# A change to a kernel

A Trainium2 kernel in raw Bass. Each change is traced through the code before it is run; then its result is given, and at the end why.

## The inputs

From the reference program:

~~~python
kernel_name = 'mk_adj_resnorm_d2_adj_r2_215f1f'
_drawn_inputs = setup_inputs
def setup_inputs(seed: int=0):
    np.random.seed(seed)
    _w = jnp.asarray
    def _rec_inputs():
        import jax
        import jax.numpy as jnp
        _gk = jax.random.key(seed)
        x = -0.000929 + 1 * jax.random.normal(jax.random.fold_in(_gk, 1), (4096, 128), jnp.float32)
        _w = (1.0 + jnp.arange(4096, dtype=jnp.float32)) ** (-0.5)
        _w = _w / _w.mean()
        _pij = jnp.clip(0.000488281 * _w[:, None] * _w[None, :], 0.0, 1.0)
        _a = jax.random.uniform(jax.random.fold_in(_gk, 2), (4096, 4096)) < _pij
        _a = jnp.logical_or(_a, jnp.eye(4096, dtype=bool))
        _af = _a.astype(jnp.float32)
        adj = _af
        return (x, adj)
    x, adj = _rec_inputs()
    def _L0_gnn_setup():
        import jax, jax.numpy as jnp
        import numpy as np
        N = 4096
        D = 128
        EDGE_P = 0.005
        key = jax.random.key(seed)
        kx, ka, kb = jax.random.split(key, 3)
        x = jax.random.normal(kx, (N, D), dtype=jnp.float32)
        adj = (jax.random.uniform(ka, (N, N)) < EDGE_P).astype(jnp.float32)
        adj = jnp.maximum(adj, jnp.eye(N, dtype=jnp.float32))
        beta = jax.random.uniform(kb, (1,), dtype=jnp.float32)
        return {'x': x, 'adj': adj, 'beta': beta}
    _L0_gnn_all = _L0_gnn_setup()
    _L0_gnn_in = {k: v for k, v in _L0_gnn_all.items() if k in ('beta',)}
    del _L0_gnn_all
    def _L1_gnn_setup():
        import jax, jax.numpy as jnp
        import numpy as np
        N = 5000
        IN_C = 128
        OUT_C = 128
        key = jax.random.key(seed)
        k1, k2, k3 = jax.random.split(key, 3)
        x = jax.random.normal(k1, (N, IN_C), dtype=jnp.float32)
        edge_index = jax.random.uniform(k2, (N, N), dtype=jnp.float32)
        limit = float(np.sqrt(6.0 / (IN_C + OUT_C)))
        weight = jax.random.uniform(k3, (IN_C, OUT_C), dtype=jnp.float32, minval=-limit, maxval=limit)
        return {'x': x, 'edge_index': edge_index, 'weight': weight}
    _L1_gnn_all = _L1_gnn_setup()
    _L1_gnn_in = {k: v for k, v in _L1_gnn_all.items() if k in ('weight',)}
    del _L1_gnn_all
    return {'x': x, 'adj': adj, 'L0_gnn_beta': _L0_gnn_in['beta'], 'L1_gnn_weight': _L1_gnn_in['weight']}
def setup_inputs(seed=0):
    import zlib
    import numpy as np
    out = dict(_drawn_inputs(seed))
    spreads = {}
    factors = {}
    for name, (base, spread) in spreads.items():
        noise = np.random.default_rng([zlib.crc32(name.encode()), seed]).standard_normal(out[name].shape)
        drawn = base * np.exp(spread * noise) if base else spread * noise
        out[name] = jnp.asarray(drawn.astype(out[name].dtype))
    for name, factor in factors.items():
        out[name] = (out[name] * factor).astype(out[name].dtype)
    return out
~~~

## The kernel

This version passes the check below. Parts that the changes do not touch are left out, as marked.

~~~python
from contextlib import ExitStack
import concourse.bass as bass
from concourse import mybir
F32 = mybir.dt.float32
F16 = mybir.dt.float16
BF16 = mybir.dt.bfloat16
U8 = mybir.dt.uint8
I32 = mybir.dt.int32
ALU = mybir.AluOpType
ACT = mybir.ActivationFunctionType
AX = mybir.AxisListType
RMAX = bass.bass_isa.ReduceOp.max
RADD = bass.bass_isa.ReduceOp.add
P = 128
EPS_LN = 1e-5
EPS_COS = 1e-7
def resnorm_graph_kernel(nc, x, adj, beta, weight, x1_dram, sup_dram, q_dram, out):
    N, D = x.shape
    BI = 512
    NB = N // BI
    IT = BI // P
    NT = N // P
    UT = 4
    NU = NT // UT
    WT = 2 * UT
    NW = NT // WT
    XC = 2 * D + 1
    ESC = 2.0 ** 15
    USC = 2.0 ** 15
    assert D == P and NB % 2 == 0 and NW > 1
    with ExitStack() as ctx:
        def sb(name, shape, dt):
            return ctx.enter_context(nc.sbuf_tensor(name, shape, dt))
        def sem(name):
            return ctx.enter_context(nc.semaphore(name))
        adjT = sb("adjT", [P, NB, NT, BI], U8)
        stage = sb("stage", [P, 2, IT, UT * P], F32)
        uT = sb("uT", [P, 2, N], F16)
        xaug = sb("xaug", [P, NT, XC], F16)
        E = sb("E", [P, UT, BI], F32)
        eh = sb("eh", [P, UT, BI], F16)
        el = sb("el", [P, UT, BI], F16)
# ... lines 43 to 45 left out
        sup32 = sb("sup32", [P, IT, D], F32)
# ... lines 47 to 50 left out
        sup2 = sb("sup2", [P, IT, 2, D], F16)
# ... lines 52 to 54 left out
        zeros = sb("zeros", [P, P], F16)
# ... lines 56 to 67 left out
        work = adjT[:, NB - 2, :, :].rearrange("p t i -> p (t i)").bitcast(F32).rearrange("p (t d) -> p t d", d=D)
        xsc = adjT[:, NB - 3, :, :].rearrange("p t i -> p (t i)").bitcast(F32).rearrange("p (t d) -> p t d", d=D)
        sup_all = uT[:, :, :].rearrange("p a (t d) -> p (a t) d", d=2 * D)
        adjb = E[:, :, :].rearrange("p a i -> p (a i)").bitcast(BF16).rearrange("p (s i) -> p s i", i=2 * BI)
        C_RMAX, C_QMAX, C_FRO, C_G0, C_G1, C_G2 = 0, 1, 2, 3, 4, 5
        C_PX, C_PF, C_XS, C_XI, C_SS, C_SI, C_B, C_BS, C_BB, C_T, C_T2 = range(6, 17)
        def col(c):
            return sc[:, c:c + 1]
        psum = ctx.enter_context(nc.psum_tensor("psum", [P, 8, 512], F32))
        S = [psum[:, b, :] for b in range(2)]
        T = [psum[:, 2 + b, :].bitcast(BF16).rearrange("p (t i) -> p t i", i=BI) for b in range(2)]
        O = [psum[:, 4 + b, :] for b in range(IT)]
        CB = [4, 0]
        x_in = sem("x_in")
        w_in = sem("w_in")
        beta_in = sem("beta_in")
# ... lines 84 to 100 left out
        slot_done = sem("slot_done")
        mask_filled = sem("mask_filled")
        mask_stored = sem("mask_stored")
        masked = sem("masked")
        hi_done = sem("hi_done")
        lo_done = sem("lo_done")
        pv_done = sem("pv_done")
        o_read = sem("o_read")
# ... lines 109 to 113 left out
        sup_hi = sem("sup_hi")
        sup_split = sem("sup_split")
        u_done = sem("u_done")
        sup_stored = sem("sup_stored")
        sup_in = sem("sup_in")
        adjb_v = sem("adjb_v")
        adjb_a = sem("adjb_a")
        agg_done = sem("agg_done")
        c_ready = sem("c_ready")
        c_read = sem("c_read")
        x1_in = [sem(f"x1_in{b}") for b in range(2)]
        y_done = sem("y_done")
        y_stored = sem("y_stored")
        adj_v = adj.rearrange("(b t p) (u c) -> b u p t c", p=P, t=IT, c=UT * P)
        x_v = x.rearrange("(b t p) d -> b p t d", p=P, t=IT)
        x1_v = x1_dram.rearrange("(b t p) d -> b p t d", p=P, t=IT)
        sup_v = sup_dram.rearrange("(b t p) d -> b p t d", p=P, t=IT)
        sup_l = sup_dram.rearrange("(t p) d -> p t d", p=P)
        q_v = q_dram.rearrange("a (t p) -> (a t) p", p=P)
        out_v = out.rearrange("(b t p) d -> b p t d", p=P, t=IT)
        block = ctx.enter_context(nc.Block())
        def slots_before(b):
            return b * (NT + 2) - 2
# ... lines 137 to 142 left out
        def bank_of(b, w, k):
            late = not (isinstance(b, int) and b == 0) and isinstance(w, int) and w == 0 and k >= UT + 2
            return (k + late) % 2
        def first(b, w):
            return isinstance(b, int) and b == 0 and isinstance(w, int) and w == 0
        @block.sync
        def _(sp):
            for c in range(4):
                s = slice(c * NT // 4, (c + 1) * NT // 4)
                sp.dma_start(xfull[:, s, :], x.rearrange("(t p) d -> p t d", p=P)[:, s, :]).then_inc(x_in, 16)
            sp.dma_start(w_sb[:, :], weight).then_inc(w_in, 16)
            sp.dma_start(col(C_B), beta.rearrange("(a b) -> a b", a=1).to_broadcast([P, 1])).then_inc(beta_in, 16)
            def load_unit(b, u, slot):
                sp.dma_start(stage[:, slot, :, :], adj_v[b, u, :, :, :]).then_inc(adj_in[slot], 16)
            def load_units(b, w):
                for s in range(2):
                    if not first(b, w):
                        sp.wait_ge(mask_filled, (b * NU + 2 * w + s - 1) * 2)
                    load_unit(b, 2 * w + s, s)
            def store_block(b):
                sp.wait_ge(x1_done, b + 1)
                sp.dma_start(x1_v[b], x1[:, :, :]).then_inc(x1_stored, 16)
                sp.wait_ge(sup_split, b + 1)
                sp.dma_start(sup_v[b], sup2[:, :, :, :].rearrange("p t a d -> p t (a d)")).then_inc(sup_stored, 16)
            def load_xres(b):
                sp.dma_start(xres[:, :, :], x_v[b]).then_inc(xres_in, 16)
            def load_q_row(b):
                if not isinstance(b, int) or b > 0:
                    sp.wait_ge(masked, NT * b)
                sp.dma_start(q_row[:, :], q_dram[0:1, bass.ds(b * BI, BI)].to_broadcast([P, BI])).then_inc(q_row_in, 16)
            load_xres(0)
            load_units(0, 0)
            sp.wait_ge(q_moved, 1)
            sp.dma_start(q_v, q_T[:, :]).then_inc(q_stored, 16)
            sp.wait_ge(q_stored, 16)
            load_q_row(0)
            with sp.Fori(1, NW) as w:
                load_units(0, w)
            with sp.Fori(1, NB) as b:
                load_units(b, 0)
                load_q_row(b)
                load_units(b, 1)
                store_block(b - 1)
                load_xres(b)
                with sp.Fori(2, NW) as w:
                    load_units(b, w)
            store_block(NB - 1)
            sp.wait_ge(slot_filled, slots_before(NB))
            sp.wait_ge(sup_stored, 16 * NB)
            sp.dma_start(sup_all, sup_l).then_inc(sup_in, 16)
            sp.wait_ge(x1_stored, 16 * NB)
            for r in range(NB):
                if r >= 2:
                    sp.wait_ge(y_stored, 16 * (r - 1))
                sp.dma_start(stage[:, r % 2, :, 0:D], x1_v[r]).then_inc(x1_in[r % 2], 16)
                if r >= 1:
                    sp.wait_ge(y_done, r)
                    sp.dma_start(out_v[r - 1], stage[:, (r - 1) % 2, :, 2 * D:3 * D]).then_inc(y_stored, 16)
            sp.wait_ge(y_done, NB)
            sp.dma_start(out_v[NB - 1], stage[:, (NB - 1) % 2, :, 2 * D:3 * D]).then_inc(y_stored, 16)
            sp.wait_ge(y_stored, 16 * NB)
        @block.gpsimd
        def _(pool):
            nc.gpsimd.memset(ident[:, :], 0.0).then_inc(consts, 1)
            nc.gpsimd.memset(zeros[:, :], 0.0).then_inc(consts, 1)
            nc.gpsimd.memset(xaug[:, :, D:D + 1], 1.0).then_inc(consts, 1)
            nc.gpsimd.memset(half_pow[:, :], -0.5).then_inc(consts, 1)
            pool.wait_ge(consts, 4)
# ... lines 211 to 228 left out
        def _(act):
# ... lines 230 to 237 left out
            def exp_tile(b, w, k):
                c = slot_of(b, w, k)
                n = b * NT + w * WT + k
                act.wait_ge(slot_filled, c + 1)
                act.wait_ge(scaled, (n + 1) * small + 1)
                if not (first(b, w) and k < UT):
                    act.wait_ge(lo_done, n - UT + 1)
                nc.scalar.activation(E[:, k % UT, :], S[bank_of(b, w, k)], ACT.Exp,
                                     bias=col(C_BB), scale=col(C_BS)).then_inc(slot_done, 1)
            def store_masks(b, w, k):
                p = (b * NT + w * WT + k) // 2 if isinstance(b, int) and isinstance(w, int) else b * (NT // 2) + w * UT + k // 2
                act.wait_ge(mask_filled, p + 1)
                nc.scalar.activation(adjT[:, b, bass.ds(w * WT + k, 2), :], T[(k // 2) % 2], ACT.Copy).then_inc(mask_stored, 1)
            def rows_T(b, slot):
                act.wait_ge(slot_filled, slot + 1)
                if not isinstance(b, int) or b > 0:
                    act.wait_ge(sup_split, b)
                nc.scalar.activation(x1T, S[0], ACT.Copy).then_inc(slot_done, 1)
            def sup_out(b, slot):
                act.wait_ge(slot_filled, slot + 1)
                nc.scalar.activation(sup32[:, :, :].rearrange("p t d -> p (t d)"), S[1], ACT.Copy,
                                     scale=col(C_SS)).then_inc(slot_done, 1)
            def step(b, w):
                for k in range(0, WT, 2):
                    store_masks(b, w, k)
                    exp_tile(b, w, k)
                    exp_tile(b, w, k + 1)
            step(0, 0)
            with act.Fori(1, NW) as w:
                step(0, w)
            with act.Fori(1, NB) as b:
                for k in range(0, UT + 2, 2):
                    store_masks(b, 0, k)
                    exp_tile(b, 0, k)
                    exp_tile(b, 0, k + 1)
                rows_T(b - 1, slots_before(b) + UT + 2)
                store_masks(b, 0, UT + 2)
                exp_tile(b, 0, UT + 2)
                exp_tile(b, 0, UT + 3)
                sup_out(b - 1, slots_before(b) + WT + 1)
                with act.Fori(1, NW) as w:
                    step(b, w)
            rows_T(NB - 1, slots_before(NB))
            sup_out(NB - 1, slots_before(NB) + 1)
            def widen(r, g):
                for s in (1, 3):
                    if not (r == 0 and isinstance(g, int)):
                        act.wait_ge(agg_done, r * NT + g * 4 + s - 3)
                    nc.scalar.activation(adjb[:, s, :].rearrange("p (b i) -> p b i", i=BI),
                                         adjT[:, 2 * r:2 * r + 2, g * 4 + s, :], ACT.Copy).then_inc(adjb_a, 1)
            act.wait_ge(lo_done, NB * NT)
            widen(0, 0)
            for r in range(NB // 2):
                with act.Fori(int(r == 0), NT // 4) as g:
                    widen(r, g)
        @block.vector
        def _(dve):
# ... lines 295 to 346 left out
            HB = BI // 2
# ... lines 348 to 370 left out
            def mask_tile(b, w, k):
                n = b * NT + w * WT + k
                with dve.If(small > 0):
                    add_small_term(b, w, k)
                p = b * (NT // 2) + w * UT + k // 2
                dve.wait_ge(slot_done, slot_of(b, w, k) + 1)
                dve.wait_ge(mask_stored, p + 1)
                nc.vector.scalar_tensor_tensor(out=E[:, k % UT, :], in0=E[:, k % UT, :], scalar=ESC,
                                               in1=adjT[:, b, w * WT + k, :], op0=ALU.mult,
                                               op1=ALU.mult).then_inc(masked, 1)
            def split_hi(n, k, fresh=False):
                dve.wait_ge(masked, n + 1)
                if not fresh:
                    dve.wait_ge(pv_done, n - UT + 1)
                nc.vector.tensor_copy(eh[:, k % UT, :], E[:, k % UT, :]).then_inc(hi_done, 1)
            def split_lo(n, k):
                dve.wait_ge(hi_done, n + 1)
                nc.vector.tensor_tensor(el[:, k % UT, :], E[:, k % UT, :], eh[:, k % UT, :],
                                        ALU.subtract).then_inc(lo_done, 1)
            def step(b, w, ks=range(WT)):
                for k in ks:
                    n = b * NT + w * WT + k
                    mask_tile(b, w, k)
                    if not (first(b, w) and k == 0):
                        split_lo(n - 1, k - 1)
                    split_hi(n, k, first(b, w) and k < UT)
            def layer_stats(src, o, base):
                for t in range(IT):
                    last = nc.vector.bn_stats(stats[:, o + t, :], src(t))
                last.then_inc(chain, 1)
                dve.wait_ge(chain, base + 1)
                s_ = slice(o, o + IT)
                nc.vector.tensor_tensor(tmp[:, 0, s_], stats[:, s_, 1], stats[:, s_, 4], ALU.add)
                nc.vector.tensor_tensor(tmp[:, 1, s_], stats[:, s_, 1], stats[:, s_, 4], ALU.subtract)
                nc.vector.tensor_tensor(tmp[:, 2, s_], stats[:, s_, 2], stats[:, s_, 5], ALU.add).then_inc(chain, 1)
                dve.wait_ge(chain, base + 2)
                nc.vector.tensor_scalar(tmp[:, 2, s_], tmp[:, 2, s_], 1.0 / D, EPS_LN, ALU.mult, ALU.add)
                nc.vector.scalar_tensor_tensor(out=tmp[:, 1, s_], in0=tmp[:, 1, s_], scalar=0.25, in1=tmp[:, 1, s_],
                                               op0=ALU.mult, op1=ALU.mult)
                nc.vector.tensor_scalar_mul(mean[:, s_], tmp[:, 0, s_], 0.5).then_inc(chain, 1)
                dve.wait_ge(chain, base + 3)
                nc.vector.tensor_tensor(rstd[:, s_], tmp[:, 1, s_], tmp[:, 2, s_], ALU.add).then_inc(stats_done, 1)
            def normalise(dst, src, o, done):
                dve.wait_ge(rstd_done, done)
                for t in range(IT):
                    last = nc.vector.tensor_scalar(dst(t), src(t), mean[:, o + t:o + t + 1],
                                                   rstd[:, o + t:o + t + 1], ALU.subtract, ALU.mult)
                return last
            def norm_rows(b):
                if not isinstance(b, int) or b > 0:
                    dve.wait_ge(x1_stored, 16 * b)
                normalise(lambda t: x1[:, t, :], lambda t: h[:, t, :], 0, b + 1).then_inc(x1_done, 1)
            def split_sup(b, slot):
                dve.wait_ge(slot_done, slot + 1)
                if not isinstance(b, int) or b > 0:
                    dve.wait_ge(sup_stored, 16 * b)
                nc.vector.tensor_copy(sup2[:, :, 0, :], sup32[:, :, :]).then_inc(sup_hi, 1)
                dve.wait_ge(sup_hi, b + 1)
                nc.vector.tensor_tensor(sup2[:, :, 1, :], sup32[:, :, :], sup2[:, :, 0, :],
                                        ALU.subtract).then_inc(sup_split, 1)
            def rows(b):
                dve.wait_ge(pv_done, (b + 1) * NT)
                dve.wait_ge(xres_in, 16 * (b + 1))
                nc.vector.reciprocal(rden[:, :], psum[:, 4:4 + IT, D]).then_inc(chain, 1)
                dve.wait_ge(chain, 6 * b + 1)
                nc.vector.tensor_scalar_mul(rden[:, :], rden[:, :], col(C_XI)).then_inc(chain, 1)
                dve.wait_ge(chain, 6 * b + 2)
                for t in range(IT):
                    last = nc.vector.scalar_tensor_tensor(out=h[:, t, :], in0=O[t][:, D + 1:XC], scalar=rden[:, t:t + 1],
                                                          in1=xres[:, t, :], op0=ALU.mult, op1=ALU.add)
                last.then_inc(chain, 1)
                dve.wait_ge(chain, 6 * b + 3)
                for t in range(IT):
                    last = nc.vector.scalar_tensor_tensor(out=h[:, t, :], in0=O[t][:, 0:D], scalar=rden[:, t:t + 1],
                                                          in1=h[:, t, :], op0=ALU.mult, op1=ALU.add)
                last.then_inc(o_read, 1)
                dve.wait_ge(o_read, b + 1)
                layer_stats(lambda t: h[:, t, :], 0, 6 * b + 3)
            step(0, 0)
            with dve.Fori(1, NW) as w:
                step(0, w)
            with dve.Fori(1, NB) as b:
                step(b, 0, range(UT))
                rows(b - 1)
                step(b, 0, range(UT, UT + 1))
                norm_rows(b - 1)
                step(b, 0, range(UT + 1, WT))
                step(b, 1, range(1))
                split_sup(b - 1, slots_before(b) + WT + 1)
                step(b, 1, range(1, WT))
                with dve.Fori(2, NW) as w:
                    step(b, w)
            split_lo(NB * NT - 1, UT - 1)
            rows(NB - 1)
            norm_rows(NB - 1)
            split_sup(NB - 1, slots_before(NB) + 1)
            def widen(r, g):
                for s in (0, 2):
                    if not (r == 0 and isinstance(g, int)):
                        dve.wait_ge(agg_done, r * NT + g * 4 + s - 3)
                    nc.vector.tensor_copy(adjb[:, s, :].rearrange("p (b i) -> p b i", i=BI),
                                          adjT[:, 2 * r:2 * r + 2, g * 4 + s, :]).then_inc(adjb_v, 1)
            def finish(r):
                half = (r // 2) % 2
                dve.wait_ge(c_ready, r // 2 + 1)
                dve.wait_ge(x1_in[r % 2], 16 * (r // 2 + 1))
                base = 6 * NB + 4 * r
                st = stage[:, r % 2, :, :]
                for part in range(2):
                    for t in range(IT):
                        i = (r % 2) * IT + t
                        c = psum[:, CB[half] + i // 2, (i % 2) * 256 + (1 - part) * D:(i % 2) * 256 + (2 - part) * D]
                        src = st[:, t, 0:D] if part == 0 else st[:, t, D:2 * D]
                        last = nc.vector.scalar_tensor_tensor(out=st[:, t, D:2 * D], in0=c, scalar=col(C_SI),
                                                              in1=src, op0=ALU.mult, op1=ALU.add)
                    if part == 0:
                        last.then_inc(chain, 1)
                        dve.wait_ge(chain, base + 1)
                last.then_inc(c_read, 1)
                dve.wait_ge(c_read, r + 1)
                o = IT * (r % 2)
                layer_stats(lambda t: st[:, t, D:2 * D], o, base + 1)
            def normalise_y(r):
                st = stage[:, r % 2, :, :]
                normalise(lambda t: st[:, t, 2 * D:3 * D], lambda t: st[:, t, D:2 * D], IT * (r % 2),
                          NB + r + 1).then_inc(y_done, 1)
            dve.wait_ge(lo_done, NB * NT)
            dve.wait_ge(hi_done, NB * NT)
            widen(0, 0)
            for r in range(NB // 2):
                with dve.Fori(int(r == 0), NT // 4) as g:
                    widen(r, g)
                if r >= 1:
                    finish(2 * r - 2)
                    finish(2 * r - 1)
                    normalise_y(2 * r - 2)
                    normalise_y(2 * r - 1)
            finish(NB - 2)
            finish(NB - 1)
            normalise_y(NB - 2)
            normalise_y(NB - 1)
        @block.tensor
        def _(pe):
            pe.wait_ge(consts, 5)
            for g in range(NT // 4):
                pe.wait_ge(u_done, g + 1)
                if g >= 4:
                    pe.wait_ge(uT_lo, g - 3)
# ... lines 519 to 526 left out
            def masks(b, w, k):
                p = b * (NT // 2) + w * UT + k // 2
                s = k // UT
                if not (first(b, w) and k < 4):
                    pe.wait_ge(mask_stored, p - 1)
                if k % UT == 0:
                    pe.wait_ge(adj_in[s], (b * NW + w + 1) * 16)
                for kk in (k, k + 1):
                    for t in range(IT):
                        c = kk % UT
                        src = stage[:, s, t, c * P:(c + 1) * P].bitcast(BF16)[:, 1::2]
                        last = nc.tensor.transpose(T[(k // 2) % 2][:, kk % 2, t * P:(t + 1) * P], src, identb[:, :])
                last.then_inc(mask_filled, 1)
            def wait_slot(c):
                if not isinstance(c, int) or c >= 2:
                    pe.wait_ge(slot_done, c - 1)
            def scores(b, w, k):
                c = slot_of(b, w, k)
                wait_slot(c)
                j = (w * WT + k) * P
                i = b * BI
                o = S[bank_of(b, w, k)]
                hj, lj = uT[:, 0, bass.ds(j, P)], uT[:, 1, bass.ds(j, P)]
                hi, li = uT[:, 0, bass.ds(i, BI)], uT[:, 1, bass.ds(i, BI)]
                nc.tensor.matmul(o, hj, hi, start=True, stop=False)
                nc.tensor.matmul(o, hj, li, start=False, stop=False)
                nc.tensor.matmul(o, lj, hi, start=False, stop=True).then_inc(slot_filled, 1)
            def weigh(n, jt, k, stop=False):
                pe.wait_ge(lo_done, n + 1)
                for t in range(IT):
                    nc.tensor.matmul(O[t][:, 0:D + 1], el[:, k % UT, t * P:(t + 1) * P], xaug[:, jt, 0:D + 1],
                                     start=False, stop=False)
                    last = nc.tensor.matmul(O[t][:, 0:XC], eh[:, k % UT, t * P:(t + 1) * P], xaug[:, jt, :],
                                            start=False, stop=stop and k == UT - 1)
                last.then_inc(pv_done, 1)
            def clear():
                for t in range(IT):
                    nc.tensor.matmul(O[t][:, 0:XC], zeros[:, :], xaug[:, 0, :], start=True, stop=False)
            def step(b, w, weigh_first=True, ks=range(WT), stop=False):
                for k in ks:
                    if k % 2 == 0:
                        masks(b, w, k)
                    scores(b, w, k)
                    if weigh_first or k >= UT:
                        weigh(b * NT + w * WT + k - UT, (w * WT + k - UT) % NT if isinstance(w, int) else w * WT + k - UT,
                              k, stop)
            def rows_T(b, c, fourth):
                pe.wait_ge(x1_done, b + 1)
                wait_slot(c)
                for t in range(IT):
                    last = nc.tensor.transpose(S[0][:, t * P:(t + 1) * P], x1[:, t, :], ident[:, :])
                last.then_inc(slot_filled, 1)
            def sup(b, c):
                pe.wait_ge(slot_done, c)
                for t in range(IT):
                    last = nc.tensor.matmul(S[1][:, t * P:(t + 1) * P], x1T[:, t * P:(t + 1) * P], w_sb[:, :],
                                            start=True, stop=True)
                last.then_inc(slot_filled, 1)
            pe.wait_ge(pro, 17)
            pe.wait_ge(w_in, 16)
            step(0, 0, weigh_first=False, ks=range(UT))
            clear()
            step(0, 0, ks=range(UT, WT))
            with pe.Fori(1, NW) as w:
                step(0, w)
            with pe.Fori(1, NB) as b:
                step(b, 0, ks=range(UT), stop=True)
                pe.wait_ge(o_read, b)
                clear()
                step(b, 0, ks=range(UT, UT + 2))
                rows_T(b - 1, slots_before(b) + UT + 2, False)
                step(b, 0, ks=range(UT + 2, WT))
                sup(b - 1, slots_before(b) + WT + 1)
                with pe.Fori(1, NW) as w:
                    step(b, w)
            for k in range(UT):
                weigh(NB * NT - UT + k, NT - UT + k, k, stop=True)
            rows_T(NB - 1, slots_before(NB), False)
            sup(NB - 1, slots_before(NB) + 1)
            pe.wait_ge(sup_in, 16)
            for r in range(NB // 2):
                cb = CB[r % 2]
                if r == 0:
                    pe.wait_ge(o_read, NB)
                if r == 1:
                    pe.wait_ge(slot_done, slots_before(NB) + 2)
                if r >= 2:
                    pe.wait_ge(c_read, 2 * (r - 1))
                for i in range(4):
                    nc.tensor.matmul(psum[:, cb + i, :], zeros[:, :], sup_all[:, 0:2, :].rearrange("p a d -> p (a d)"),
                                     start=True, stop=False, skip_group_check=True)
                with pe.Fori(0, NT // 4) as g:
                    for s in range(4):
                        ready = adjb_v if s % 2 == 0 else adjb_a
                        pe.wait_ge(ready, r * (NT // 2) + g * 2 + s // 2 + 1)
                        for i in range(2 * IT):
                            last = nc.tensor.matmul(psum[:, cb + i // 2, (i % 2) * 256:(i % 2) * 256 + 256],
                                                    adjb[:, s, i * P:(i + 1) * P], sup_all[:, g * 4 + s, :],
                                                    start=False, stop=False, skip_group_check=True)
                        last.then_inc(agg_done, 1)
                for i in range(4):
                    last = nc.tensor.matmul(psum[:, cb + i, :], zeros[:, :], sup_all[:, 0:2, :].rearrange("p a d -> p (a d)"),
                                            start=False, stop=True, skip_group_check=True)
                last.then_inc(c_ready, 1)
def kernel(x, adj, L0_gnn_beta, L1_gnn_weight):
    import numpy as np
    import concourse.bacc as bacc
    from concourse.bass_utils import run_bass_kernel_spmd
    nc = bacc.Bacc("TRN2", target_bir_lowering=False, num_devices=1)
    N, D = x.shape
    arrays = {"in_x": x, "in_adj": adj, "in_beta": L0_gnn_beta, "in_weight": L1_gnn_weight}
    arrays = {k: np.ascontiguousarray(v) for k, v in arrays.items()}
    aps = [nc.dram_tensor(k, v.shape, mybir.dt.from_np(v.dtype), kind="ExternalInput").ap() for k, v in arrays.items()]
    x1_dram = nc.dram_tensor("x1_rows", (N, D), F32).ap()
    sup_dram = nc.dram_tensor("support_parts", (N, 2 * D), F16).ap()
    q_dram = nc.dram_tensor("norms", (1, N), F32).ap()
    out = nc.dram_tensor("out", (N, D), F32, kind="ExternalOutput").ap()
# ... lines 644 to 646 left out
~~~

## The check

Each version is built for the chip and then run in the instruction-level simulator with its race detector on. The run must end, and the outputs must be finite and agree with the reference within bounds. A version can fail by a data race, a semaphore race, a deadlock, NaN or inf, wrong values, a read of memory that it has not written, or a refusal by the build. The simulator fills memory that was never written with NaN and refuses most reads of bytes that still belong to an earlier tile.

## Change 1, to the kernel above

~~~diff
--- before.py
+++ after.py
@@ -68,6 +68,7 @@
         work = adjT[:, NB - 2, :, :].rearrange("p t i -> p (t i)").bitcast(F32).rearrange("p (t d) -> p t d", d=D)
         xsc = adjT[:, NB - 3, :, :].rearrange("p t i -> p (t i)").bitcast(F32).rearrange("p (t d) -> p t d", d=D)
         sup_all = uT[:, :, :].rearrange("p a (t d) -> p (a t) d", d=2 * D)
+        sup_last = sup_all[:, NT - IT:NT, :].rearrange("p t (a d) -> p t a d", d=D)
         adjb = E[:, :, :].rearrange("p a i -> p (a i)").bitcast(BF16).rearrange("p (s i) -> p s i", i=2 * BI)
         C_RMAX, C_QMAX, C_FRO, C_G0, C_G1, C_G2 = 0, 1, 2, 3, 4, 5
         C_PX, C_PF, C_XS, C_XI, C_SS, C_SI, C_B, C_BS, C_BB, C_T, C_T2 = range(6, 17)
@@ -77,7 +78,8 @@
         S = [psum[:, b, :] for b in range(2)]
         T = [psum[:, 2 + b, :].bitcast(BF16).rearrange("p (t i) -> p t i", i=BI) for b in range(2)]
         O = [psum[:, 4 + b, :] for b in range(IT)]
-        CB = [4, 0]
+        CB = [4, 6]
+        NG = NT // 8
         x_in = sem("x_in")
         w_in = sem("w_in")
         beta_in = sem("beta_in")
@@ -102,7 +104,8 @@
         mask_filled = sem("mask_filled")
         mask_stored = sem("mask_stored")
         masked = sem("masked")
-        hi_done = sem("hi_done")
+        hi_v = sem("hi_v")
+        hi_a = sem("hi_a")
         lo_done = sem("lo_done")
         pv_done = sem("pv_done")
         o_read = sem("o_read")
@@ -119,11 +122,10 @@
         adjb_v = sem("adjb_v")
         adjb_a = sem("adjb_a")
         agg_done = sem("agg_done")
-        c_ready = sem("c_ready")
         c_read = sem("c_read")
         x1_in = [sem(f"x1_in{b}") for b in range(2)]
         y_done = sem("y_done")
-        y_stored = sem("y_stored")
+        y_stored = [sem(f"y_stored{b}") for b in range(2)]
         adj_v = adj.rearrange("(b t p) (u c) -> b u p t c", p=P, t=IT, c=UT * P)
         x_v = x.rearrange("(b t p) d -> b p t d", p=P, t=IT)
         x1_v = x1_dram.rearrange("(b t p) d -> b p t d", p=P, t=IT)
@@ -159,9 +161,11 @@
                     if not first(b, w):
                         sp.wait_ge(mask_filled, (b * NU + 2 * w + s - 1) * 2)
                     load_unit(b, 2 * w + s, s)
-            def store_block(b):
+            def store_x1(b):
                 sp.wait_ge(x1_done, b + 1)
                 sp.dma_start(x1_v[b], x1[:, :, :]).then_inc(x1_stored, 16)
+            def store_block(b):
+                store_x1(b)
                 sp.wait_ge(sup_split, b + 1)
                 sp.dma_start(sup_v[b], sup2[:, :, :, :].rearrange("p t a d -> p t (a d)")).then_inc(sup_stored, 16)
             def load_xres(b):
@@ -186,21 +190,28 @@
                 load_xres(b)
                 with sp.Fori(2, NW) as w:
                     load_units(b, w)
-            store_block(NB - 1)
             sp.wait_ge(slot_filled, slots_before(NB))
-            sp.wait_ge(sup_stored, 16 * NB)
-            sp.dma_start(sup_all, sup_l).then_inc(sup_in, 16)
+            sp.wait_ge(sup_stored, 16 * (NB - 1))
+            sp.dma_start(sup_all[:, 0:NT - IT, :], sup_l[:, 0:NT - IT, :]).then_inc(sup_in, 16)
+            store_x1(NB - 1)
             sp.wait_ge(x1_stored, 16 * NB)
-            for r in range(NB):
-                if r >= 2:
-                    sp.wait_ge(y_stored, 16 * (r - 1))
-                sp.dma_start(stage[:, r % 2, :, 0:D], x1_v[r]).then_inc(x1_in[r % 2], 16)
-                if r >= 1:
-                    sp.wait_ge(y_done, r)
-                    sp.dma_start(out_v[r - 1], stage[:, (r - 1) % 2, :, 2 * D:3 * D]).then_inc(y_stored, 16)
-            sp.wait_ge(y_done, NB)
-            sp.dma_start(out_v[NB - 1], stage[:, (NB - 1) % 2, :, 2 * D:3 * D]).then_inc(y_stored, 16)
-            sp.wait_ge(y_stored, 16 * NB)
+            def load_x1(r, slot):
+                if not (isinstance(r, int) and r < 2):
+                    sp.wait_ge(c_read, r - 1)
+                sp.dma_start(stage[:, slot, :, 0:D], x1_v[r]).then_inc(x1_in[slot], 16)
+            def store_y(r, slot):
+                sp.wait_ge(y_done, r + 1)
+                sp.dma_start(out_v[r], stage[:, slot, :, 2 * D:3 * D]).then_inc(y_stored[slot], 16)
+            load_x1(0, 0)
+            load_x1(1, 1)
+            with sp.Fori(1, NB // 2) as rr:
+                for s in range(2):
+                    load_x1(rr * 2 + s, s)
+                    store_y(rr * 2 + s - 2, s)
+            store_y(NB - 2, 0)
+            store_y(NB - 1, 1)
+            sp.wait_ge(y_stored[0], 8 * NB)
+            sp.wait_ge(y_stored[1], 8 * NB)
         @block.gpsimd
         def _(pool):
             nc.gpsimd.memset(ident[:, :], 0.0).then_inc(consts, 1)
@@ -257,38 +268,45 @@
                 act.wait_ge(slot_filled, slot + 1)
                 nc.scalar.activation(sup32[:, :, :].rearrange("p t d -> p (t d)"), S[1], ACT.Copy,
                                      scale=col(C_SS)).then_inc(slot_done, 1)
-            def step(b, w):
-                for k in range(0, WT, 2):
+            def split_hi(b, w, k):
+                n = b * NT + w * WT + k
+                act.wait_ge(masked, n + 1)
+                if not (first(b, w) and k < UT):
+                    act.wait_ge(pv_done, n - UT + 1)
+                nc.scalar.activation(eh[:, k % UT, :], E[:, k % UT, :], ACT.Copy).then_inc(hi_a, 1)
+            def step(b, w, ks=range(0, WT, 2)):
+                for k in ks:
                     store_masks(b, w, k)
                     exp_tile(b, w, k)
+                    if not (first(b, w) and k == 0):
+                        split_hi(b, w, k - 1)
                     exp_tile(b, w, k + 1)
             step(0, 0)
             with act.Fori(1, NW) as w:
                 step(0, w)
             with act.Fori(1, NB) as b:
-                for k in range(0, UT + 2, 2):
-                    store_masks(b, 0, k)
-                    exp_tile(b, 0, k)
-                    exp_tile(b, 0, k + 1)
+                step(b, 0, range(0, UT + 2, 2))
                 rows_T(b - 1, slots_before(b) + UT + 2)
-                store_masks(b, 0, UT + 2)
-                exp_tile(b, 0, UT + 2)
-                exp_tile(b, 0, UT + 3)
+                step(b, 0, range(UT + 2, WT, 2))
                 sup_out(b - 1, slots_before(b) + WT + 1)
                 with act.Fori(1, NW) as w:
                     step(b, w)
-            rows_T(NB - 1, slots_before(NB))
-            sup_out(NB - 1, slots_before(NB) + 1)
+            split_hi(NB - 1, NW, -1)
             def widen(r, g):
                 for s in (1, 3):
-                    if not (r == 0 and isinstance(g, int)):
-                        act.wait_ge(agg_done, r * NT + g * 4 + s - 3)
-                    nc.scalar.activation(adjb[:, s, :].rearrange("p (b i) -> p b i", i=BI),
-                                         adjT[:, 2 * r:2 * r + 2, g * 4 + s, :], ACT.Copy).then_inc(adjb_a, 1)
+                    if not (isinstance(r, int) and r == 0 and isinstance(g, int) and g == 0):
+                        act.wait_ge(agg_done, r * (NT // 2) + g * 4 + s - 3)
+                    nc.scalar.activation(adjb[:, s, :].rearrange("p (t i) -> p t i", i=BI),
+                                         adjT[:, r, bass.ds((g * 4 + s) * 2, 2), :], ACT.Copy).then_inc(adjb_a, 1)
             act.wait_ge(lo_done, NB * NT)
-            widen(0, 0)
-            for r in range(NB // 2):
-                with act.Fori(int(r == 0), NT // 4) as g:
+            for g in range(NG):
+                widen(0, g)
+                if g == 1:
+                    rows_T(NB - 1, slots_before(NB))
+                if g == 2:
+                    sup_out(NB - 1, slots_before(NB) + 1)
+            with act.Fori(1, NB) as r:
+                with act.Fori(0, NG) as g:
                     widen(r, g)
         @block.vector
         def _(dve):
@@ -378,22 +396,25 @@
                 nc.vector.scalar_tensor_tensor(out=E[:, k % UT, :], in0=E[:, k % UT, :], scalar=ESC,
                                                in1=adjT[:, b, w * WT + k, :], op0=ALU.mult,
                                                op1=ALU.mult).then_inc(masked, 1)
-            def split_hi(n, k, fresh=False):
+            def split_hi(b, w, k):
+                n = b * NT + w * WT + k
                 dve.wait_ge(masked, n + 1)
-                if not fresh:
+                if not (first(b, w) and k < UT):
                     dve.wait_ge(pv_done, n - UT + 1)
-                nc.vector.tensor_copy(eh[:, k % UT, :], E[:, k % UT, :]).then_inc(hi_done, 1)
-            def split_lo(n, k):
-                dve.wait_ge(hi_done, n + 1)
+                nc.vector.tensor_copy(eh[:, k % UT, :], E[:, k % UT, :]).then_inc(hi_v, 1)
+            def split_lo(b, w, k):
+                half = b * (NT // 2) + w * (WT // 2)
+                dve.wait_ge(hi_v if k % 2 == 0 else hi_a, half + (k // 2 + 1 if k > 0 else 1 if k == 0 else 0))
                 nc.vector.tensor_tensor(el[:, k % UT, :], E[:, k % UT, :], eh[:, k % UT, :],
                                         ALU.subtract).then_inc(lo_done, 1)
-            def step(b, w, ks=range(WT)):
+            def step(b, w, ks=range(0, WT, 2)):
                 for k in ks:
-                    n = b * NT + w * WT + k
                     mask_tile(b, w, k)
+                    split_hi(b, w, k)
                     if not (first(b, w) and k == 0):
-                        split_lo(n - 1, k - 1)
-                    split_hi(n, k, first(b, w) and k < UT)
+                        split_lo(b, w, k - 1)
+                    mask_tile(b, w, k + 1)
+                    split_lo(b, w, k)
             def layer_stats(src, o, base):
                 for t in range(IT):
                     last = nc.vector.bn_stats(stats[:, o + t, :], src(t))
@@ -424,9 +445,10 @@
                 dve.wait_ge(slot_done, slot + 1)
                 if not isinstance(b, int) or b > 0:
                     dve.wait_ge(sup_stored, 16 * b)
-                nc.vector.tensor_copy(sup2[:, :, 0, :], sup32[:, :, :]).then_inc(sup_hi, 1)
+                dst = sup_last if isinstance(b, int) and b == NB - 1 else sup2
+                nc.vector.tensor_copy(dst[:, :, 0, :], sup32[:, :, :]).then_inc(sup_hi, 1)
                 dve.wait_ge(sup_hi, b + 1)
-                nc.vector.tensor_tensor(sup2[:, :, 1, :], sup32[:, :, :], sup2[:, :, 0, :],
+                nc.vector.tensor_tensor(dst[:, :, 1, :], sup32[:, :, :], dst[:, :, 0, :],
                                         ALU.subtract).then_inc(sup_split, 1)
             def rows(b):
                 dve.wait_ge(pv_done, (b + 1) * NT)
@@ -450,36 +472,32 @@
             with dve.Fori(1, NW) as w:
                 step(0, w)
             with dve.Fori(1, NB) as b:
-                step(b, 0, range(UT))
+                step(b, 0, range(0, UT, 2))
                 rows(b - 1)
-                step(b, 0, range(UT, UT + 1))
+                step(b, 0, range(UT, UT + 2, 2))
                 norm_rows(b - 1)
-                step(b, 0, range(UT + 1, WT))
-                step(b, 1, range(1))
+                step(b, 0, range(UT + 2, WT, 2))
+                step(b, 1, range(0, 2, 2))
                 split_sup(b - 1, slots_before(b) + WT + 1)
-                step(b, 1, range(1, WT))
+                step(b, 1, range(2, WT, 2))
                 with dve.Fori(2, NW) as w:
                     step(b, w)
-            split_lo(NB * NT - 1, UT - 1)
+            split_lo(NB - 1, NW, -1)
             rows(NB - 1)
-            norm_rows(NB - 1)
-            split_sup(NB - 1, slots_before(NB) + 1)
             def widen(r, g):
                 for s in (0, 2):
-                    if not (r == 0 and isinstance(g, int)):
-                        dve.wait_ge(agg_done, r * NT + g * 4 + s - 3)
-                    nc.vector.tensor_copy(adjb[:, s, :].rearrange("p (b i) -> p b i", i=BI),
-                                          adjT[:, 2 * r:2 * r + 2, g * 4 + s, :]).then_inc(adjb_v, 1)
-            def finish(r):
-                half = (r // 2) % 2
-                dve.wait_ge(c_ready, r // 2 + 1)
-                dve.wait_ge(x1_in[r % 2], 16 * (r // 2 + 1))
+                    if not (isinstance(r, int) and r == 0 and isinstance(g, int) and g == 0):
+                        dve.wait_ge(agg_done, r * (NT // 2) + g * 4 + s - 3)
+                    nc.vector.tensor_copy(adjb[:, s, :].rearrange("p (t i) -> p t i", i=BI),
+                                          adjT[:, r, bass.ds((g * 4 + s) * 2, 2), :]).then_inc(adjb_v, 1)
+            def finish(r, slot):
+                dve.wait_ge(agg_done, (r + 1) * (NT // 2))
+                dve.wait_ge(x1_in[slot], 16 * (r // 2 + 1) if isinstance(r, int) else 8 * (r - slot) + 16)
                 base = 6 * NB + 4 * r
-                st = stage[:, r % 2, :, :]
+                st = stage[:, slot, :, :]
                 for part in range(2):
                     for t in range(IT):
-                        i = (r % 2) * IT + t
-                        c = psum[:, CB[half] + i // 2, (i % 2) * 256 + (1 - part) * D:(i % 2) * 256 + (2 - part) * D]
+                        c = psum[:, CB[slot] + t // 2, (t % 2) * 256 + (1 - part) * D:(t % 2) * 256 + (2 - part) * D]
                         src = st[:, t, 0:D] if part == 0 else st[:, t, D:2 * D]
                         last = nc.vector.scalar_tensor_tensor(out=st[:, t, D:2 * D], in0=c, scalar=col(C_SI),
                                                               in1=src, op0=ALU.mult, op1=ALU.add)
@@ -488,27 +506,32 @@
                         dve.wait_ge(chain, base + 1)
                 last.then_inc(c_read, 1)
                 dve.wait_ge(c_read, r + 1)
-                o = IT * (r % 2)
-                layer_stats(lambda t: st[:, t, D:2 * D], o, base + 1)
-            def normalise_y(r):
-                st = stage[:, r % 2, :, :]
-                normalise(lambda t: st[:, t, 2 * D:3 * D], lambda t: st[:, t, D:2 * D], IT * (r % 2),
+                layer_stats(lambda t: st[:, t, D:2 * D], IT * slot, base + 1)
+            def normalise_y(r, slot):
+                st = stage[:, slot, :, :]
+                if not (isinstance(r, int) and r < 2):
+                    dve.wait_ge(y_stored[slot], 8 * (r - slot))
+                normalise(lambda t: st[:, t, 2 * D:3 * D], lambda t: st[:, t, D:2 * D], IT * slot,
                           NB + r + 1).then_inc(y_done, 1)
-            dve.wait_ge(lo_done, NB * NT)
-            dve.wait_ge(hi_done, NB * NT)
-            widen(0, 0)
-            for r in range(NB // 2):
-                with dve.Fori(int(r == 0), NT // 4) as g:
+            for g in range(NG):
+                widen(0, g)
+                if g == 0:
+                    norm_rows(NB - 1)
+                if g == 2:
+                    split_sup(NB - 1, slots_before(NB) + 1)
+            def round_(r, slot):
+                widen(r, 0)
+                finish(r - 1, 1 - slot)
+                widen(r, 1)
+                normalise_y(r - 1, 1 - slot)
+                with dve.Fori(2, NG) as g:
                     widen(r, g)
-                if r >= 1:
-                    finish(2 * r - 2)
-                    finish(2 * r - 1)
-                    normalise_y(2 * r - 2)
-                    normalise_y(2 * r - 1)
-            finish(NB - 2)
-            finish(NB - 1)
-            normalise_y(NB - 2)
-            normalise_y(NB - 1)
+            round_(1, 1)
+            with dve.Fori(1, NB // 2) as rr:
+                round_(rr * 2, 0)
+                round_(rr * 2 + 1, 1)
+            finish(NB - 1, 1)
+            normalise_y(NB - 1, 1)
         @block.tensor
         def _(pe):
             pe.wait_ge(consts, 5)
@@ -551,26 +574,39 @@
                 nc.tensor.matmul(o, hj, hi, start=True, stop=False)
                 nc.tensor.matmul(o, hj, li, start=False, stop=False)
                 nc.tensor.matmul(o, lj, hi, start=False, stop=True).then_inc(slot_filled, 1)
-            def weigh(n, jt, k, stop=False):
+            def weigh(n, jt, k, start=False, stop=False):
                 pe.wait_ge(lo_done, n + 1)
                 for t in range(IT):
-                    nc.tensor.matmul(O[t][:, 0:D + 1], el[:, k % UT, t * P:(t + 1) * P], xaug[:, jt, 0:D + 1],
-                                     start=False, stop=False)
-                    last = nc.tensor.matmul(O[t][:, 0:XC], eh[:, k % UT, t * P:(t + 1) * P], xaug[:, jt, :],
-                                            start=False, stop=stop and k == UT - 1)
+                    def hi():
+                        return nc.tensor.matmul(O[t][:, 0:XC], eh[:, k % UT, t * P:(t + 1) * P], xaug[:, jt, :],
+                                                start=start, stop=stop)
+                    def lo():
+                        return nc.tensor.matmul(O[t][:, 0:D + 1], el[:, k % UT, t * P:(t + 1) * P],
+                                                xaug[:, jt, 0:D + 1], start=False, stop=False)
+                    if stop:
+                        lo()
+                        last = hi()
+                    else:
+                        hi()
+                        last = lo()
                 last.then_inc(pv_done, 1)
-            def clear():
-                for t in range(IT):
-                    nc.tensor.matmul(O[t][:, 0:XC], zeros[:, :], xaug[:, 0, :], start=True, stop=False)
-            def step(b, w, weigh_first=True, ks=range(WT), stop=False):
+            def weigh_tile(b, w, k):
+                jt = w * WT + k - UT
+                if isinstance(jt, int):
+                    jt %= NT
+                weigh(b * NT + w * WT + k - UT, jt, k, start=isinstance(w, int) and w == 0 and k == UT,
+                      stop=isinstance(w, int) and w == 0 and k == UT - 1)
+            def step(b, w, ks=range(0, WT, 2), before=None):
                 for k in ks:
-                    if k % 2 == 0:
-                        masks(b, w, k)
+                    masks(b, w, k)
                     scores(b, w, k)
-                    if weigh_first or k >= UT:
-                        weigh(b * NT + w * WT + k - UT, (w * WT + k - UT) % NT if isinstance(w, int) else w * WT + k - UT,
-                              k, stop)
-            def rows_T(b, c, fourth):
+                    scores(b, w, k + 1)
+                    if before and k == UT:
+                        before()
+                    if not (first(b, w) and k < UT):
+                        weigh_tile(b, w, k)
+                        weigh_tile(b, w, k + 1)
+            def rows_T(b, c):
                 pe.wait_ge(x1_done, b + 1)
                 wait_slot(c)
                 for t in range(IT):
@@ -584,50 +620,52 @@
                 last.then_inc(slot_filled, 1)
             pe.wait_ge(pro, 17)
             pe.wait_ge(w_in, 16)
-            step(0, 0, weigh_first=False, ks=range(UT))
-            clear()
-            step(0, 0, ks=range(UT, WT))
+            step(0, 0)
             with pe.Fori(1, NW) as w:
                 step(0, w)
             with pe.Fori(1, NB) as b:
-                step(b, 0, ks=range(UT), stop=True)
-                pe.wait_ge(o_read, b)
-                clear()
-                step(b, 0, ks=range(UT, UT + 2))
-                rows_T(b - 1, slots_before(b) + UT + 2, False)
-                step(b, 0, ks=range(UT + 2, WT))
+                step(b, 0, range(0, UT + 2, 2), before=lambda: pe.wait_ge(o_read, b))
+                rows_T(b - 1, slots_before(b) + UT + 2)
+                step(b, 0, range(UT + 2, WT, 2))
                 sup(b - 1, slots_before(b) + WT + 1)
                 with pe.Fori(1, NW) as w:
                     step(b, w)
             for k in range(UT):
-                weigh(NB * NT - UT + k, NT - UT + k, k, stop=True)
-            rows_T(NB - 1, slots_before(NB), False)
-            sup(NB - 1, slots_before(NB) + 1)
-            pe.wait_ge(sup_in, 16)
-            for r in range(NB // 2):
-                cb = CB[r % 2]
-                if r == 0:
-                    pe.wait_ge(o_read, NB)
-                if r == 1:
-                    pe.wait_ge(slot_done, slots_before(NB) + 2)
-                if r >= 2:
-                    pe.wait_ge(c_read, 2 * (r - 1))
-                for i in range(4):
-                    nc.tensor.matmul(psum[:, cb + i, :], zeros[:, :], sup_all[:, 0:2, :].rearrange("p a d -> p (a d)"),
-                                     start=True, stop=False, skip_group_check=True)
-                with pe.Fori(0, NT // 4) as g:
-                    for s in range(4):
-                        ready = adjb_v if s % 2 == 0 else adjb_a
-                        pe.wait_ge(ready, r * (NT // 2) + g * 2 + s // 2 + 1)
-                        for i in range(2 * IT):
-                            last = nc.tensor.matmul(psum[:, cb + i // 2, (i % 2) * 256:(i % 2) * 256 + 256],
-                                                    adjb[:, s, i * P:(i + 1) * P], sup_all[:, g * 4 + s, :],
-                                                    start=False, stop=False, skip_group_check=True)
-                        last.then_inc(agg_done, 1)
-                for i in range(4):
-                    last = nc.tensor.matmul(psum[:, cb + i, :], zeros[:, :], sup_all[:, 0:2, :].rearrange("p a d -> p (a d)"),
-                                            start=False, stop=True, skip_group_check=True)
-                last.then_inc(c_ready, 1)
+                weigh(NB * NT - UT + k, NT - UT + k, k, stop=k == UT - 1)
+            def aggregate(r, g, slot):
+                opens = isinstance(g, int) and g == 0
+                for s in range(4):
+                    ready = adjb_v if s % 2 == 0 else adjb_a
+                    pe.wait_ge(ready, r * (NT // 4) + g * 2 + s // 2 + 1)
+                    if isinstance(r, int) and r == 0 and opens and s == 0:
+                        pe.wait_ge(sup_in, 16)
+                    for j in range(2):
+                        for t in range(IT):
+                            last = nc.tensor.matmul(psum[:, CB[slot] + t // 2, (t % 2) * 256:(t % 2) * 256 + 256],
+                                                    adjb[:, s, (j * IT + t) * P:(j * IT + t + 1) * P],
+                                                    sup_all[:, (g * 4 + s) * 2 + j, :],
+                                                    start=opens and s == 0 and j == 0 and t % 2 == 0,
+                                                    stop=False, skip_group_check=True)
+                    last.then_inc(agg_done, 1)
+            def round_(r, slot):
+                if not (isinstance(r, int) and r < 2):
+                    pe.wait_ge(c_read, r - 1)
+                aggregate(r, 0, slot)
+                with pe.Fori(1, NG - 1) as g:
+                    aggregate(r, g, slot)
+                aggregate(r, NG - 1, slot)
+            pe.wait_ge(o_read, NB)
+            for g in range(NG):
+                if g == 2:
+                    rows_T(NB - 1, slots_before(NB))
+                if g == NG - 1:
+                    sup(NB - 1, slots_before(NB) + 1)
+                    pe.wait_ge(sup_split, NB)
+                aggregate(0, g, 0)
+            round_(1, 1)
+            with pe.Fori(1, NB // 2) as rr:
+                round_(rr * 2, 0)
+                round_(rr * 2 + 1, 1)
 def kernel(x, adj, L0_gnn_beta, L1_gnn_weight):
     import numpy as np
     import concourse.bacc as bacc
~~~

### Trace

1. The diff in order, with N=4096, NB=8, NT=32, IT=4, UT=4, WT=8, NW=4.
 - Views: `sup_last`, tiles 28..31 of `sup_all` (bytes of `uT`). `CB=[4,6]`, `NG=4`.
 - Semaphores: `hi_done` becomes `hi_v`/`hi_a`; `c_ready` goes; `y_stored` becomes a pair.
 - SP: `store_x1`; sup load cut to tiles 0..27 before the last x1 store; new x1/y loop.
 - ACT: `split_hi` for odd tiles; `widen` reads one block, two j tiles; last `rows_T`/`sup_out` move among widens.
 - DVE: pairwise `step`; last `split_sup` goes to `sup_last`; `finish`/`normalise_y` once per round; the waits on `lo_done`/`hi_done` before widening go.
 - PE: two scores then two weighs; `clear` replaced by `start=`; aggregation in 8 rounds of 2 banks, without zero matmuls.

2. Split counters. `half = b*16 + w*4`. Tile 0 waits `hi_v>=1`; tile 1 waits `hi_a>=1`; k=-1 at w=1 waits `hi_a>=4`, and tiles 1,3,5,7 have made 4. Python gives -1%2=1 and -1%4=3, so the semaphore and buffer are right. The last one, `split_lo(NB-1, NW, -1)`, waits 112+16=128, and ACT has 128 odd tiles, the last from `split_hi(NB-1, NW, -1)` with n=255. Each semaphore has one incrementing engine.

3. Buffers of the split. Could ACT write `eh[1]` for tile 5 while PE reads tile 1? It waits `pv_done>=2`, so weigh 1 is complete. DVE's `el[1]` write waits `hi_a`, which follows that wait. `exp_tile` for tile n waits `lo_done>=n-3`, and that lo follows the hi read of tile n-4 through `hi_a`/`hi_v`. ACT reads E only after `masked>=n+1`. `weigh` waits `lo_done>=n+1`, hence the hi write as well. No pair is left open.

4. Does the pairing deadlock? Take even n. PE: scores n, n+1, then weigh n-4, n-3. Weigh n-3 needs lo n-3, made in DVE step n-2, which needs hi n-3 from ACT step n-2. That hi needs weigh n-7, PE step n-4. DVE hi n needs weigh n-4, issued after scores n+1, which need only exp n-1 from ACT step n-2. Exp n+1 needs lo n-3. Every need points to an earlier step or a prefix of the current one.

5. Block change, b=1. PE k=2 weighs tile 31 with stop, giving `pv_done=32`; `rows(0)` needs 32, after DVE steps 0 and 2. At k=4 PE issues scores 4,5, then waits `o_read>=1`, which `rows(0)` provides. DVE step 4 needs weigh 0, which PE issues before `rows_T`; `norm_rows(0)` then raises `x1_done`. Sup at slot 34b+7 waits exp 7 and the x1T copy. DVE now also masks tile 9 before `split_sup`; its unit is loaded by `load_units(b, 1)` before `store_block(b-1)`, so SP does not hold it back. Banks alternate by slot: tile 5 bank 1, rows_T 0, tile 6 bank 1, tile 7 bank 0, sup 1.

6. Accumulation without `clear`. Tile 0 of each block arrives at w==0, k==UT with `start=True` on the hi product over 0:257; lo then adds on 0:129. Under the Trainium skill's PSUM page, the first write clears the written bits for the bank and overwrites. Lo for t uses bank 4+t only after its own hi. The stop tile does lo first, hi last, over all 257 columns. The zero-based index wraps: -4%32=28. Outside w=0 it needs no wrap, because w>=1.

7. Aggregation start. In each bank two 256-column groups live. `start` is true only for t=0 and t=2 at g=0, s=0, j=0. For t=1 the other half has bits just cleared over the full 2 KiB bank, so it overwrites; after that all add. This agrees with the same page. `stop` is never true; the page says last_mm has no effect, and the matmuls carry `skip_group_check=True`. Whether the builder objects to a group never closed is not shown by the printed lines.

8. Indices. `adjb[:, s]` holds `adjT[:, r, 2(4g+s)+j, :]`, 1024 bf16 elements. PE takes column (j*4+t)*128 with `sup_all` tile 2(4g+s)+j; last is 2*15+1=31. Output t goes to bank CB+t//2, and `finish` reads the same place, lo half then hi half. Correct sums.

9. Removed DVE waits before widening. DVE writes E slots 0 and 2; is an E reader outstanding? `rows(NB-1)` waits `pv_done>=256`, which follows `lo_done>=256`, and every hi precedes its lo. ACT keeps its own `lo_done` wait. Closed without the removed lines.

10. Slot reuse in adjb: wait `agg_done >= 16r+4g+s-3`. At (0,1,0): 1; at (1,0,0): 13, the count after (0,3,0); at (7,3,3): 124. Ready waits are 8r+2g+s//2+1; the last is 64, and each engine makes 64.

11. Round-0 tail. PE: g0, g1, rows_T (slot 270), g2, sup (271), `sup_split>=8`, g3. DVE: widen 0, norm_rows, widen 1, widen 2 (agg 5, 7), split_sup, widen 3. ACT: widen 0, 1, rows_T, 2, sup_out, 3. g2 needs ACT's rows_T, issued earlier by PE; sup waits 271 exps and copies; split_sup waits `slot_done>=272`. No cycle.

12. `sup_last` bytes: could scores still read `uT`? Slot 271 follows all scores on PE, and DVE waits for it. The SP load covers tiles 0..27 after `slot_filled>=270` and `sup_stored>=112`, exactly seven stores. g=3 reads 24..31 after both `sup_in` and `sup_split`. g=0..2 stop at tile 23. Tiles 28..31 have a writer in time, so the missing DRAM block is never read.

13. Banks between rounds: round 0 uses 4,5 and round 1 uses 6,7, both after `o_read>=8`. Round r waits `c_read>=r-1`, the finish of r-2; `finish(r)` waits `agg_done>=16(r+1)`. PE and DVE never share a bank there.

14. x1 and y. `finish(2)` in register form waits 8*2+16=32 on `x1_in[0]`; `finish(7,1)` waits 64. `load_x1(2)` waits `c_read>=1`. `normalise_y(2)` waits `y_stored[0]>=16`; r=7 waits 48. Final waits are 64 each, four stores each. `store_y(0)` needs `y_done>=1`, given in DVE round 1; `load_x1(3)` needs `finish(1)` in round 2, which needs x1 tile 1 already loaded. No cycle. Chain is 48+4r, still 4 increments per finish. Stats slots keep the order 0,4,0,4; the Pool lines for `rsqrt_rows` are left out. So are `add_small_term` and `slot_of`.

15. Weighing: no printed line yields a fault. The riskiest new access is the DVE write into `sup_last` over live `uT`, closed by `dve.wait_ge(slot_done, slot + 1)`. The remaining doubt is the unclosed accumulation group in the builder. The forecast is a pass.

Verdict before the run: it passes the check (chance of passing: 86 in 100).

### Result

The version passed the check.

## Why change 1 passed

A near version failed with a semaphore race:

~~~text
SemaphoreRace: DVE (I-3962) waits for semaphore $147 y_stored >= 16, which can be met by SP (I-233) (incremented it to 16) and also by SP (I-247) (incremented it to 32): on hardware the wait may pass after either.
~~~

From that version to this one:

~~~diff
--- before.py
+++ after.py
@@ -126,5 +126,5 @@
         x1_in = [sem(f"x1_in{b}") for b in range(2)]
         y_done = sem("y_done")
-        y_stored = sem("y_stored")
+        y_stored = [sem(f"y_stored{b}") for b in range(2)]
         adj_v = adj.rearrange("(b t p) (u c) -> b u p t c", p=P, t=IT, c=UT * P)
         x_v = x.rearrange("(b t p) d -> b p t d", p=P, t=IT)
@@ -202,5 +202,5 @@
             def store_y(r, slot):
                 sp.wait_ge(y_done, r + 1)
-                sp.dma_start(out_v[r], stage[:, slot, :, 2 * D:3 * D]).then_inc(y_stored, 16)
+                sp.dma_start(out_v[r], stage[:, slot, :, 2 * D:3 * D]).then_inc(y_stored[slot], 16)
             load_x1(0, 0)
             load_x1(1, 1)
@@ -211,5 +211,6 @@
             store_y(NB - 2, 0)
             store_y(NB - 1, 1)
-            sp.wait_ge(y_stored, 16 * NB)
+            sp.wait_ge(y_stored[0], 8 * NB)
+            sp.wait_ge(y_stored[1], 8 * NB)
         @block.gpsimd
         def _(pool):
@@ -510,5 +511,5 @@
                 st = stage[:, slot, :, :]
                 if not (isinstance(r, int) and r < 2):
-                    dve.wait_ge(y_stored, 16 * (r - 1))
+                    dve.wait_ge(y_stored[slot], 8 * (r - slot))
                 normalise(lambda t: st[:, t, 2 * D:3 * D], lambda t: st[:, t, D:2 * D], IT * slot,
                           NB + r + 1).then_inc(y_done, 1)
~~~

The easiest place to break is the reuse of `stage[:, slot, :, 2 * D:3 * D]`. `normalise_y(r)` rewrites it after the store of y(r-2) has read it. `load_x1` waits only on `c_read`, so SP can have `store_y(0)` and `store_y(1)` in flight together.

In the near version both stores increment one `y_stored`, and DVE waits for `16 * (r - 1)`, which is 16 at r=2. The message says this wait can be met by SP (I-233), bringing it to 16, or by SP (I-247), bringing it to 32. These are likely the stores of y(0) and y(1). The count does not say which store has landed.

Here DVE waits `dve.wait_ge(y_stored[slot], 8 * (r - slot))`: 16 on `y_stored[0]` at r=2. The next increment there is `store_y(2)`, which needs `y_done` of 3, raised only after that wait. At r=7 the wait is 48 on `y_stored[1]`, and the fourth store follows it likewise.

The first kernel could use one semaphore: at r=2 SP waited for 16 before it issued the store of y(1).

The deciding rule, that a wait must not be reachable by different unordered increments, comes from the message. The Trainium skill's DMA page says the same of two DMAs in flight on one semaphore.

The trace in hindsight. The forecast was right. Step 14 covers the deciding place, but only by its thresholds: 16 at r=2, 48 at r=7 and 64 at the end are correct. It did not test whether another store in flight could meet the wait, which is the fault of the near version. Step 15 ranked the `sup_last` write as riskiest; its closure by `slot_done` of 272 holds.



Step 5 used slot numbers that depend on the left-out `slot_of`, and step 14 left `rsqrt_rows` open. The result settles that the builder accepts the accumulation groups without `stop`, the doubt of steps 7 and 15. It shows no chip run.

To carry over. When a change lets two DMA stores be in flight together, check for each wait on their semaphore whether the other store's increment could meet it. One semaphore per slot suffices where the slot's next store is issued only after that wait.
